# A change to a kernel

A Trainium2 kernel in Tile for eight cores. Each change is traced through the code before it is run; then its result is given, and at the end why.

## The reference

~~~python
import numpy as np
import jax
import jax.numpy as jnp
def _softmax(x, axis=-1):
    return jax.nn.softmax(x, axis=axis)
def _gelu(x):
    return jax.nn.gelu(x, approximate=True)
def _silu(x):
    return jax.nn.silu(x)
def _sigmoid(x):
    return jax.nn.sigmoid(x)
def _layernorm(x, axis=-1, eps=1e-05):
    m = jnp.mean(x, axis=axis, keepdims=True)
    v = jnp.var(x, axis=axis, keepdims=True)
    return (x - m) / jnp.sqrt(v + eps)
def _scatter_add(tgt, idx, src, axis=0):
    return tgt.at[idx].add(src)
def _segment_sum(src, seg, n):
    return jax.ops.segment_sum(src, seg, n)
kernel_name = 'mk_adj_resnorm_d1_adj_r2_4501f5'
def setup_float32(seed: int=0):
    np.random.seed(seed)
    _w = jnp.asarray
    def _rec_inputs():
        import jax
        import jax.numpy as jnp
        _gk = jax.random.key(0)
        x = -9.806e-05 + 1 * jax.random.normal(jax.random.fold_in(_gk, 1), (8192, 128), jnp.float32)
        _w = (1.0 + jnp.arange(8192, dtype=jnp.float32)) ** (-0.5)
        _w = _w / _w.mean()
        _pij = jnp.clip(0.00195312 * _w[:, None] * _w[None, :], 0.0, 1.0)
        _a = jax.random.uniform(jax.random.fold_in(_gk, 2), (8192, 8192)) < _pij
        _af = _a.astype(jnp.float32)
        adj = _af
        return (x, adj)
    x, adj = _rec_inputs()
    def _L0_gnn_setup():
        import jax, jax.numpy as jnp
        import numpy as np
        N, IN, H, C = (2048, 128, 4, 32)
        HC = H * C
        EDGE_P = 0.008
        def _linear_params(key, fan_in, fan_out, bias=True):
            k1, k2 = jax.random.split(key)
            lim = 1.0 / np.sqrt(fan_in)
            W = jax.random.uniform(k1, (fan_in, fan_out), jnp.float32, -lim, lim)
            if not bias:
                return W
            b = jax.random.uniform(k2, (fan_out,), jnp.float32, -lim, lim)
            return (W, b)
        def _transformer_conv(x, adj, Wq, bq, Wk, bk, Wv, bv, Ws, bs, Wb):
            n = x.shape[0]
            q = (x @ Wq + bq).reshape(n, H, C)
            k = (x @ Wk + bk).reshape(n, H, C)
            v = (x @ Wv + bv).reshape(n, H, C)
            attn = jnp.einsum('nhc,mhc->hnm', q, k) / np.float32(np.sqrt(C))
            mask = adj == 0.0
            neg = jnp.where(mask[None], -jnp.inf, attn)
            m = jnp.max(neg, axis=-1, keepdims=True)
            all_inf = jnp.isneginf(m)
            e = jnp.where(mask[None], 0.0, jnp.exp(neg - jnp.where(all_inf, 0.0, m)))
            denom = jnp.sum(e, axis=-1, keepdims=True)
            alpha = e / jnp.where(denom == 0.0, 1.0, denom)
            out = jnp.einsum('hnm,mhc->hnc', alpha, v)
            out = jnp.transpose(out, (1, 2, 0)).reshape(n, C * H)
            x_r = x @ Ws + bs
            beta = jax.nn.sigmoid(jnp.concatenate([out, x_r, out - x_r], axis=-1) @ Wb)
            return beta * x_r + (1.0 - beta) * out
        key = jax.random.key(0)
        ks = jax.random.split(key, 7)
        x = jax.random.normal(ks[0], (N, IN), jnp.float32)
        adj = (jax.random.uniform(ks[1], (N, N)) < EDGE_P).astype(jnp.float32)
        Wq, bq = _linear_params(ks[2], IN, HC)
        Wk, bk = _linear_params(ks[3], IN, HC)
        Wv, bv = _linear_params(ks[4], IN, HC)
        Ws, bs = _linear_params(ks[5], IN, HC)
        Wb = _linear_params(ks[6], 3 * HC, 1, bias=False)
        return dict(x=x, adj=adj, Wq=Wq, bq=bq, Wk=Wk, bk=bk, Wv=Wv, bv=bv, Ws=Ws, bs=bs, Wb=Wb)
    _L0_gnn_all = _L0_gnn_setup()
    _L0_gnn_in = {k: v for k, v in _L0_gnn_all.items() if k in ('Wq', 'bq', 'Wk', 'bk', 'Wv', 'bv', 'Ws', 'bs', 'Wb')}
    del _L0_gnn_all
    return {'x': x, 'adj': adj, 'L0_gnn_Wq': _L0_gnn_in['Wq'], 'L0_gnn_bq': _L0_gnn_in['bq'], 'L0_gnn_Wk': _L0_gnn_in['Wk'], 'L0_gnn_bk': _L0_gnn_in['bk'], 'L0_gnn_Wv': _L0_gnn_in['Wv'], 'L0_gnn_bv': _L0_gnn_in['bv'], 'L0_gnn_Ws': _L0_gnn_in['Ws'], 'L0_gnn_bs': _L0_gnn_in['bs'], 'L0_gnn_Wb': _L0_gnn_in['Wb']}
def reference_float32(x, adj, L0_gnn_Wq, L0_gnn_bq, L0_gnn_Wk, L0_gnn_bk, L0_gnn_Wv, L0_gnn_bv, L0_gnn_Ws, L0_gnn_bs, L0_gnn_Wb):
    import jax
    import jax.numpy as jnp
    def _L0_gnn_ref(x, adj, Wq, bq, Wk, bk, Wv, bv, Ws, bs, Wb):
        import jax, jax.numpy as jnp
        import numpy as np
        N, IN, H, C = (2048, 128, 4, 32)
        HC = H * C
        EDGE_P = 0.008
        def _linear_params(key, fan_in, fan_out, bias=True):
            k1, k2 = jax.random.split(key)
            lim = 1.0 / np.sqrt(fan_in)
            W = jax.random.uniform(k1, (fan_in, fan_out), jnp.float32, -lim, lim)
            if not bias:
                return W
            b = jax.random.uniform(k2, (fan_out,), jnp.float32, -lim, lim)
            return (W, b)
        def _transformer_conv(x, adj, Wq, bq, Wk, bk, Wv, bv, Ws, bs, Wb):
            n = x.shape[0]
            q = (x @ Wq + bq).reshape(n, H, C)
            k = (x @ Wk + bk).reshape(n, H, C)
            v = (x @ Wv + bv).reshape(n, H, C)
            attn = jnp.einsum('nhc,mhc->hnm', q, k) / np.float32(np.sqrt(C))
            mask = adj == 0.0
            neg = jnp.where(mask[None], -jnp.inf, attn)
            m = jnp.max(neg, axis=-1, keepdims=True)
            all_inf = jnp.isneginf(m)
            e = jnp.where(mask[None], 0.0, jnp.exp(neg - jnp.where(all_inf, 0.0, m)))
            denom = jnp.sum(e, axis=-1, keepdims=True)
            alpha = e / jnp.where(denom == 0.0, 1.0, denom)
            out = jnp.einsum('hnm,mhc->hnc', alpha, v)
            out = jnp.transpose(out, (1, 2, 0)).reshape(n, C * H)
            x_r = x @ Ws + bs
            beta = jax.nn.sigmoid(jnp.concatenate([out, x_r, out - x_r], axis=-1) @ Wb)
            return beta * x_r + (1.0 - beta) * out
        return _transformer_conv(x, adj, Wq, bq, Wk, bk, Wv, bv, Ws, bs, Wb)
    x = _layernorm(x + _L0_gnn_ref(x, adj, L0_gnn_Wq, L0_gnn_bq, L0_gnn_Wk, L0_gnn_bk, L0_gnn_Wv, L0_gnn_bv, L0_gnn_Ws, L0_gnn_bs, L0_gnn_Wb), axis=-1)
    return x
_drawn_inputs = setup_float32
def setup_float32(seed=0):
    import zlib
    import numpy as np
    out = dict(_drawn_inputs(seed))
    spreads = {}
    factors = {'L0_gnn_bq': 21.456, 'L0_gnn_bk': 64.0}
    for name, (base, spread) in spreads.items():
        noise = np.random.default_rng([zlib.crc32(name.encode()), seed]).standard_normal(out[name].shape)
        drawn = base * np.exp(spread * noise) if base else spread * noise
        out[name] = jnp.asarray(drawn.astype(out[name].dtype))
    for name, factor in factors.items():
        out[name] = (out[name] * factor).astype(out[name].dtype)
    return out
def setup_inputs():
    return {k: jnp.asarray(v).astype(jnp.bfloat16) for k, v in setup_float32(0).items()}
def reference(**inputs):
    out = reference_float32(**{k: v.astype(jnp.float32) for k, v in inputs.items()})
    return jax.tree.map(lambda v: v.astype(jnp.bfloat16), out)
~~~

## The kernel

This version passes the check below.

~~~python
import math
import concourse.bass as bass
import concourse.tile as tile
from concourse import mybir
BF = mybir.dt.bfloat16
F32 = mybir.dt.float32
I32 = mybir.dt.int32
ALU = mybir.AluOpType
ACT = mybir.ActivationFunctionType
AX = mybir.AxisListType
N, D, H, C = 8192, 128, 4, 32
R = N // 8
RT = 64
SCALE = 1.0 / math.sqrt(C)
SAFE = 75.0
A, B, L, M = (64, 2), (32, 1), (64, 4), (32, 2)
ROWS = [
    [[(None, 16)]] * 4,
    [[(None, 16)], [(None, 8), (A, 8)], [(A, 16)], [(B, 16)]],
    [[(None, 12), (A, 4)], [(A, 8), (B, 8)], [(B, 16)], [(L, 16)]],
    [[(None, 8), (A, 8)], [(B, 16)], [(L, 16)], [(L, 16)]],
    [[(None, 8), (A, 8)], [(B, 16)], [(L, 16)], [(M, 16)]],
    [[(None, 4), (A, 12)], [(B, 16)], [(L, 16)], [(M, 16)]],
    [[(None, 4), (A, 4), (B, 8)], [(L, 16)], [(M, 16)], [(M, 16)]],
    [[(None, 4), (A, 4), (B, 8)], [(L, 16)], [(M, 16)], [(M, 16)]],
]
PASSES = [(0, 7), (1, 6), (2, 5), (3, 4)]
def input_shard_spec():
    return {}
def kernel(tc, ins, outs):
    nc = tc.nc
    out = outs[0]
    pid = nc.partition_id()
    x, adj = ins["x"], ins["adj"]
    x_own = x[:, :].rearrange("(r c) f -> c r f", c=8)[bass.ds(pid, 1)]
    adj_own = adj[:, :].rearrange("(r c) m -> c r m", c=8)[bass.ds(pid, 1)]
    PS = bass.MemoryType.PSUM
    with tc.tile_pool(name="const", bufs=1) as cp:
        W = {}
        xoT = cp.tile([128, 1, R], BF, name="xoT")
        K = cp.tile([128, 64, 128], BF, name="K")
        xT = K[:].rearrange("p (o b) f -> p o (b f)", o=1)
        def load_x(i):
            nc.sync.dma_start_transpose(out=xT[:, :, i * 1024 : (i + 1) * 1024], in_=x[i * 1024 : (i + 1) * 1024, :])
        load_x(0)
        bvb4 = cp.tile([128, 8, 2, C], BF, name="bvb4")
        bvf = bvb4[:].rearrange("p (b h) k c -> p b (h k c)", b=4)
        bq = cp.tile([128, 1], BF, name="bq")
        for k in ("Wq", "Wk", "Wv"):
            W[k] = cp.tile([128, 128], BF, name=k)
            nc.scalar.dma_start(out=W[k][:], in_=ins["L0_gnn_" + k][:, :])
            if k == "Wq":
                nc.scalar.dma_start(out=bq[:], in_=ins["L0_gnn_bq"][:].rearrange("(p o) -> p o", o=1))
        nc.gpsimd.dma_start(
            out=bvf[:, 0, :], in_=ins["L0_gnn_bv"][:].rearrange("(o p) -> o p", o=1).broadcast_to([128, 128])
        )
        kT = cp.tile([128, N], BF, name="kT")
        qT = cp.tile([128, R], BF, name="qT")
        Q = cp.tile([128, H, R], BF, name="Q")
        nc.vector.memset(Q[:], 0.0)
        V = cp.tile([128, 64, 2, 96], BF, name="V")
        nc.gpsimd.memset(V[:, 0:16, :, 32:64], 1.0)
        iot = cp.tile([128, 128], F32, name="iot")
        nc.gpsimd.iota(iot[:], pattern=[[1, 128]], base=0, channel_multiplier=-1, allow_small_or_imprecise_dtypes=True)
        ident = cp.tile([128, 128], F32, name="ident")
        tri = cp.tile([128, 128], BF, name="tri")
        onesm = cp.tile([128, 128], BF, name="onesm")
        nc.gpsimd.tensor_copy(out=bvf[:, 1:4, :], in_=bvf[:, 0:1, :].broadcast_to([128, 3, 128]))
        nc.gpsimd.memset(V[:, 16:32, :, 32:64], 1.0)
        vals = cp.tile([128, 448], BF, name="vals")
        vals32 = cp.tile([128, 448], BF, name="vals32")
        nc.gpsimd.memset(vals32[:], 0.0)
        nc.gpsimd.memset(vals[:], 0.0)
        slots = cp.tile([128, 1, 64, 2], BF, name="slots")
        nc.gpsimd.iota(slots[:, 0], pattern=[[1, 64], [0, 2]], base=1, channel_multiplier=0, allow_small_or_imprecise_dtypes=True)
        VS = [cp.tile([128, 4, 2, 96], BF, name=f"VS{i}") for i in range(9)]
        xo = cp.tile([128, 8, 128], BF, name="xo")
        xrh = cp.tile([128, 8, 128], F32, name="xrh")
        base = cp.tile([128, 8, 128], F32, name="base")
        c23 = cp.tile([128, 8], F32, name="c23")
        w13 = cp.tile([128, 1, 128], F32, name="w13")
        mhalf = cp.tile([128, 8], F32, name="mhalf")
        vcol = {32: 0, 64: 0}
        def epilogue(nat, ts, fs, where, quick=False):
            nt = len(ts)
            sl = slice(ts[0], ts[-1] + 1, ts[1] - ts[0] if nt > 1 else 1)
            rec = fs.tile([128, nt, H], F32, name="rec")
            o = fs.tile([128, nt, C, H], F32, name="o")
            nc.vector.tensor_scalar(
                out=rec[:].rearrange("p t (a k) -> p t a k", k=2),
                in0=nat[:, :, :, 32:96].rearrange("p t a (k c) -> p t a k c", k=2)[:, :, :, :, 0],
                scalar1=1e-36, scalar2=None, op0=ALU.max,
            )
            nc.vector.reciprocal(out=rec[:], in_=rec[:])
            for k in range(2):
                nc.vector.tensor_tensor(
                    out=o[:].rearrange("p t c (a k) -> p t a c k", k=2)[:, :, :, :, k],
                    in0=nat[:, :, :, 96 * k : 96 * k + 32],
                    in1=rec[:].rearrange("p t (a k o) -> p t a k o", k=2, o=1)[:, :, :, k, :].broadcast_to([128, nt, 2, C]),
                    op=ALU.mult,
                )
            of = o[:].rearrange("p t c h -> p t (c h)")
            t1 = fs.tile([128, nt, 128], F32, name="t1")
            y = fs.tile([128, nt, 128], F32, name="y")
            lg = fs.tile([128, nt], F32, name="lg")
            for i in range(nt):
                nc.vector.scalar_tensor_tensor(
                    out=t1[:, i, :], in0=of[:, i, :], scalar=1.0, in1=w13[:, 0, :], op0=ALU.mult, op1=ALU.mult,
                    accum_out=lg[:, i : i + 1],
                )
            th = fs.tile([128, nt], F32, name="th")
            for i, t in enumerate(ts):
                nc.scalar.activation(
                    out=th[:, i : i + 1], in_=lg[:, i : i + 1], func=ACT.Tanh, scale=0.5, bias=c23[:, t : t + 1]
                )
            nc.vector.scalar_tensor_tensor(out=t1[:], in0=of, scalar=-0.5, in1=xrh[:, sl, :], op0=ALU.mult, op1=ALU.add)
            nc.vector.scalar_tensor_tensor(out=y[:], in0=of, scalar=0.5, in1=base[:, sl, :], op0=ALU.mult, op1=ALU.add)
            yield
            mv = fs.tile([128, nt, nc.vector.BN_AGGR_DIM], F32, name="mv")
            st = fs.tile([128, nt, nc.vector.BN_STATS_DIM], F32, name="st")
            rs = fs.tile([128, nt], F32, name="rs")
            for i in range(nt):
                nc.vector.scalar_tensor_tensor(
                    out=y[:, i, :], in0=t1[:, i, :], scalar=th[:, i : i + 1], in1=y[:, i, :], op0=ALU.mult, op1=ALU.add
                )
            for i in range(nt):
                nc.vector.bn_stats(out=st[:, i, :], in_=y[:, i, :])
            for i in range(nt):
                nc.vector.bn_aggr(out=mv[:, i, :], in_=st[:, i, :])
            nc.vector.tensor_scalar(out=rs[:], in0=mv[:, :, 1], scalar1=1e-5, scalar2=None, op0=ALU.add)
            nc.gpsimd.tensor_tensor(out=rs[:], in0=rs[:], in1=mhalf[:, 0:nt], op=ALU.pow)
            yield
            if not quick:
                yield
                yield
            for i, t in enumerate(ts):
                nc.vector.tensor_scalar(
                    out=where(t), in0=y[:, i, :], scalar1=mv[:, i, 0:1], scalar2=rs[:, i : i + 1],
                    op0=ALU.subtract, op1=ALU.mult,
                )
        with tc.tile_pool(name="sp", bufs=2, space=PS) as sp, tc.tile_pool(name="kb", bufs=1, space=PS) as kb, tc.tile_pool(
            name="vb", bufs=1, space=PS
        ) as vb, tc.tile_pool(name="mb", bufs=1, space=PS) as mb, tc.tile_pool(name="ap", bufs=1, space=PS) as ap, tc.tile_pool(
            name="adjp", bufs=13
        ) as jp, tc.tile_pool(name="ep", bufs=7) as ep, tc.tile_pool(name="gp", bufs=2) as gpool, tc.tile_pool(
            name="fs", bufs=1
        ) as fs:
            def col2(out, lhsT, rhs, start, stop):
                for i in range(2):
                    nc.tensor.matmul(
                        out(i), lhsT=lhsT(i), rhs=rhs(i), start=start, stop=stop, tile_position=(0, 64 * i)
                    )
            def col4(out, lhsT, rhs, start, stop):
                for i in range(4):
                    nc.tensor.matmul(
                        out(i), lhsT=lhsT(i), rhs=rhs(i), start=start, stop=stop, tile_position=(0, 32 * i)
                    )
            def values(v):
                v = v.rearrange("p b h f -> p (b h) f")
                return v.rearrange("p a (k c) -> p a k c", c=32)[:, :, 0:3:2, :]
            def own_rows(t, eng):
                eng.tensor_copy(
                    out=xoT[:, :, t * 128 : (t + 1) * 128],
                    in_=xT[:, 0, t * 1024 : (t + 1) * 1024].rearrange("p (r c) -> p c r", c=8)[:, bass.ds(pid, 1), :],
                )
            def project_q(c0, c1, eng):
                p = mb.tile([128, 512], F32, name="m")
                col2(
                    lambda c: p[64 * c : 64 * c + 64, 0 : c1 - c0], lambda c: W["Wq"][:, 64 * c : 64 * c + 64],
                    lambda c: xoT[:, 0, c0:c1], True, True,
                )
                if c0 == 0:
                    for h in range(H):
                        hs = slice(32 * h, 32 * h + 32)
                        nc.vector.tensor_scalar(
                            out=Q[hs, h, c0:c1], in0=p[hs, 0 : c1 - c0], scalar1=bq[hs], scalar2=None, op0=ALU.add
                        )
                nc.vector.tensor_scalar(out=qT[:, c0:c1], in0=p[:, 0 : c1 - c0], scalar1=bq[:], scalar2=None, op0=ALU.add)
                for h in range(H if c0 else 0):
                    eng.tensor_copy(out=Q[32 * h : 32 * h + 32, h, c0:c1], in_=qT[32 * h : 32 * h + 32, c0:c1])
            def late_consts():
                for v in VS:
                    nc.gpsimd.memset(v[:, :, :, 32:64], 1.0)
                nc.gpsimd.memset(mhalf[:], -0.5)
                W["Ws"] = cp.tile([128, 128], BF, name="Ws")
                nc.gpsimd.dma_start(out=W["Ws"][:], in_=ins["L0_gnn_Ws"][:, :])
                nc.gpsimd.dma_start(
                    out=bsb[:, 0, :], in_=ins["L0_gnn_bs"][:].rearrange("(o p) -> o p", o=1).broadcast_to([128, 128])
                )
                nc.gpsimd.dma_start(
                    out=wb[:], in_=ins["L0_gnn_Wb"][:, :].rearrange("(a f) o -> o a f", a=3).broadcast_to([128, 3, 128])
                )
            bsb = cp.tile([128, 1, 128], BF, name="bsb")
            bsh = cp.tile([128, 1, 128], F32, name="bsh")
            wb = cp.tile([128, 3, 128], BF, name="wb")
            w23 = cp.tile([128, 1, 128], F32, name="w23")
            def skip_path(i):
                if i == 0:
                    nc.gpsimd.tensor_scalar(out=bsh[:], in0=bsb[:], scalar1=0.5, scalar2=None, op0=ALU.mult)
                    nc.gpsimd.tensor_tensor(out=w13[:, 0, :], in0=wb[:, 0, :], in1=wb[:, 2, :], op=ALU.add)
                    nc.gpsimd.tensor_tensor(out=w23[:, 0, :], in0=wb[:, 1, :], in1=wb[:, 2, :], op=ALU.subtract)
                p = mb.tile([128, 2, 128], F32, name="m")
                for j in range(2):
                    t = 2 * i + j
                    col2(
                        lambda c: p[64 * c : 64 * c + 64, j, :],
                        lambda c: xoT[:, 0, t * 128 + 64 * c : t * 128 + 64 * c + 64], lambda c: W["Ws"][:], True, True,
                    )
                ts = slice(2 * i, 2 * i + 2)
                nc.vector.scalar_tensor_tensor(
                    out=xrh[:, ts, :], in0=p[:], scalar=0.5, in1=bsh[:].broadcast_to([128, 2, 128]), op0=ALU.mult, op1=ALU.add
                )
                nc.gpsimd.tensor_tensor(out=base[:, ts, :], in0=xrh[:, ts, :], in1=xo[:, ts, :], op=ALU.add)
                def sums():
                    pr = fs.tile([128, 2, 128], F32, name="t1")
                    for t in range(2 * i, 2 * i + 2):
                        nc.vector.scalar_tensor_tensor(
                            out=pr[:, 0, :], in0=xrh[:, t, :], scalar=1.0, in1=w23[:, 0, :], op0=ALU.mult, op1=ALU.mult,
                            accum_out=c23[:, t : t + 1],
                        )
                return sums
            def project(i):
                p = kb.tile([128, 512], F32, name="k")
                col2(
                    lambda c: p[64 * c : 64 * c + 64, :], lambda c: W["Wk"][:, 64 * c : 64 * c + 64],
                    lambda c: xT[:, 0, i * 512 : (i + 1) * 512], True, True,
                )
                nc.scalar.copy(out=kT[:, i * 512 : (i + 1) * 512], in_=p[:])
                p2 = vb.tile([128, 4, 128], F32, name="v")
                for j in range(4):
                    b = 4 * i + j
                    col2(
                        lambda c: p2[64 * c : 64 * c + 64, j, :],
                        lambda c: xT[:, 0, b * 128 + 64 * c : b * 128 + 64 * c + 64], lambda c: W["Wv"][:], True, True,
                    )
                nc.vector.tensor_tensor(
                    out=values(V[:, 4 * i : 4 * i + 4]), in0=p2[:].rearrange("p b (h k c) -> p (b h) k c", h=2, k=2),
                    in1=bvb4[:], op=ALU.add,
                )
                if i % 4 == 3:
                    g = i // 4
                    nc.sync.dma_start_transpose(
                        out=K[:, 16 * g : 16 * g + 16, :], in_=kT[:, g * 2048 : (g + 1) * 2048]
                    )
            def load(t, g):
                at = jp.tile([128, 16, 128], BF, name="at")
                nc.sync.dma_start_transpose(
                    out=at[:], in_=adj_own[0][t * 128 : (t + 1) * 128, g * 2048 : (g + 1) * 2048]
                )
                return at
            def pin(ins):
                tc.keep_in_program_order(ins)
            def dense_mask(at, nb):
                pin(nc.vector.tensor_scalar(
                    out=at[:, 0:nb, :], in0=at[:, 0:nb, :], scalar1=0.0, scalar2=None, op0=ALU.not_equal
                ))
            def flags(at, b0, nb):
                T = nb * 2
                fi = gpool.tile([128, 32], I32, name="fi", bufs=4)
                pin(nc.vector.tensor_reduce(
                    out=fi[:, 0:T].rearrange("p (b k) -> p b k", k=2),
                    in_=at[:, b0 : b0 + nb, :].bitcast(I32).rearrange("p b (k w) -> p b k w", k=2),
                    axis=AX.X, op=ALU.max, apply_absolute_value=True,
                ))
                f = gpool.tile([128, 32], BF, name="f", bufs=4)
                with tc.high_priority(offset=200):
                    nc.vector.tensor_scalar(out=f[:, 0:T], in0=fi[:, 0:T], scalar1=0, scalar2=None, op0=ALU.not_equal)
                return f
            def prefix(f, nb, cls, ps):
                Cs, Ww = cls
                T = nb * 2
                fw = f[:, 0:T].rearrange("p (w j k) -> p w j k", j=Ww, k=2)
                pw = ps[:, 0:T].rearrange("p (w j k) -> p w j k", j=Ww, k=2)
                col2(
                    lambda i: ps[64 * i : 64 * i + 64, 0:T], lambda i: tri[:, 64 * i : 64 * i + 64],
                    lambda i: f[:, 0:T], True, Ww == 1,
                )
                for d in range(1, Ww):
                    col2(
                        lambda i: pw[64 * i : 64 * i + 64, :, d:, :], lambda i: onesm[:, 0:64],
                        lambda i: fw[:, :, 0 : Ww - d, :], False, d == Ww - 1,
                    )
            def selectors(ps, f, nb, cls):
                Cs, Ww = cls
                T = nb * 2
                vt = vals if Cs == 64 else vals32
                c0 = vcol[Cs]
                vcol[Cs] += T
                val = vt[:, c0 : c0 + T]
                with tc.high_priority(offset=150):
                    nc.vector.tensor_tensor(out=val, in0=ps[:, 0:T], in1=f[:, 0:T], op=ALU.mult)
                    sel = gpool.tile([128, 2048], BF, name="sel", bufs=6)
                    sv = sel[:, 0 : Cs * T].rearrange("p (b c k) -> p b c k", c=Cs, k=2)
                    nc.vector.tensor_tensor(
                        out=sv, in0=slots[:, :, 0:Cs, :].broadcast_to([128, nb, Cs, 2]),
                        in1=val.rearrange("p (b o k) -> p b o k", o=1, k=2).broadcast_to([128, nb, Cs, 2]),
                        op=ALU.is_equal,
                    )
                return sv
            nvs = [0]
            def gather(cgs, ahead):
                n = len(cgs)
                kp = kb.tile([128, 512], F32, name="k")
                vp = vb.tile([128, 4, 128], F32, name="v")
                mp = mb.tile([128, 512], F32, name="m")
                for ci, (sv, sb, at, ab, gb, (Cs, Ww)) in enumerate(cgs):
                    for w in range(128 // Cs):
                        for j in range(Ww):
                            bi = w * Ww + j
                            base = ci * 256 + w * Cs * 2
                            col2(
                                lambda i: kp[64 * i : 64 * i + 64, base : base + Cs * 2],
                                lambda i: K[:, gb + bi, 64 * i : 64 * i + 64],
                                lambda i: sv[:, sb + bi].rearrange("p c k -> p (c k)"), j == 0, j == Ww - 1,
                            )
                for dst in range(2):
                    for ci, (sv, sb, at, ab, gb, (Cs, Ww)) in enumerate(cgs):
                        col = col2 if Cs == 64 else col4
                        for k in range(2):
                            c = 2 * ci + k
                            for j in range(Ww):
                                def lhs(i):
                                    return sv[:, sb + i * Ww + j, :, k]
                                if dst == 0:
                                    col(
                                        lambda i: vp[Cs * i : Cs * i + Cs, c, :], lhs,
                                        lambda i: values(V[:, gb + i * Ww + j : gb + i * Ww + j + 1])[:, :], j == 0, j == Ww - 1,
                                    )
                                else:
                                    col(
                                        lambda i: mp[Cs * i : Cs * i + Cs, c * RT : (c + 1) * RT], lhs,
                                        lambda i: at[:, ab + i * Ww + j, k * RT : (k + 1) * RT],
                                        j == 0, j == Ww - 1,
                                    )
                ahead(mp)
                ks = gpool.tile([128, 4, 128], BF, name="ks", bufs=4)
                for i in range(n):
                    W_ = 128 // cgs[i][5][0]
                    nc.scalar.copy(
                        out=ks[:, 2 * i : 2 * i + 2, :].rearrange("p k (w s) -> p w k s", w=W_),
                        in_=kp[:, 256 * i : 256 * i + 256].rearrange("p (w s k) -> p w k s", w=W_, k=2),
                    )
                vs = VS[nvs[0] % len(VS)]
                nvs[0] += 1
                vo, vi = values(vs[:, 0 : 2 * n]), vp[:, 0 : 2 * n, :].rearrange("p c (h k v) -> p (c h) k v", h=2, k=2)
                with tc.high_priority(offset=100):
                    if True:
                        nc.scalar.copy(out=vo, in_=vi)
                    else:
                        nc.vector.tensor_copy(out=vo, in_=vi)
                    msk = gpool.tile([128, 256], BF, name="msk", bufs=6)
                    nc.vector.tensor_scalar(
                        out=msk[:, 0 : n * 128], in0=mp[:, 0 : n * 128], scalar1=0.0, scalar2=None, op0=ALU.not_equal
                    )
                return ks, vs, msk
            work = []
            for pi, pair in enumerate(PASSES):
                dense, comp = [], []
                for side, t in enumerate(pair):
                    cur = {k: [] for k in (A, B, L, M)}
                    for g, segs in enumerate(ROWS[t]):
                        b0 = 0
                        for cls, nb in segs:
                            if cls is None:
                                for b in range(b0, b0 + nb, 2):
                                    dense.append((g, side, ("D", t, side, g, b)))
                            else:
                                per = 128 // cls[0] * cls[1]
                                for off in range(0, nb, per):
                                    cur[cls].append((g, b0, off, cls))
                                    if len(cur[cls]) == 2:
                                        comp.append((g, side, ("C", t, side, cur[cls])))
                                        cur[cls] = []
                            b0 += nb
                    left = [c for k in (A, B, L, M) for c in cur[k]]
                    for i in range(0, len(left), 2):
                        comp.append((max(c[0] for c in left[i : i + 2]), side, ("C", t, side, left[i : i + 2])))
                dense = [z[2] for z in sorted(dense, key=lambda z: z[:2] if pi else z[1::-1])]
                comp = [z[2] for z in sorted(comp, key=lambda z: z[0])]
                lead = 30 if pi == 0 else 1
                close = 4 if pi == 3 else 0
                merged, rest, di = dense[:lead], dense[lead : len(dense) - close], 0
                for i, c in enumerate(comp):
                    upto = min(i + 1, len(rest))
                    merged += rest[di:upto]
                    di = upto
                    merged.append(c)
                merged += rest[di:]
                for i, st in enumerate(merged):
                    work.append((pi, st, i == 0, i == len(merged) - 1))
                if close:
                    end = dense[len(dense) - close :]
                    assert all(st[2] == 1 for st in end)
                    for i, st in enumerate(end):
                        work.append((4, st, i == 0, i == close - 1))
            nW = len(work)
            at_of, sel_of = {}, {}
            seq = []
            def keys(w):
                st = work[w][1]
                return [(st[1], st[3])] if st[0] == "D" else [(st[1], c[0]) for c in st[3]]
            for w in range(nW):
                for k in keys(w):
                    if k not in seq:
                        seq.append(k)
            cols = {c: sum(2 * nb for k in seq for cls, nb in ROWS[k[0]][k[1]] if cls and cls[0] == c) for c in (32, 64)}
            assert cols[32] <= vals32.shape[1] and cols[64] <= vals.shape[1], cols
            def get_at(key):
                if key not in at_of:
                    at_of[key] = load(*key)
                return at_of[key]
            prj = [0]
            def need_blocks(w):
                hi = 0
                for v in range(min(w, nW - 1) + 1):
                    st = work[v][1]
                    hi = max(hi, st[3] * 16 + st[4] + 2 if st[0] == "D" else max(c[0] for c in st[3]) * 16 + 16)
                while prj[0] * 4 < hi:
                    project(prj[0])
                    prj[0] += 1
            need = []
            for w in range(nW):
                need.append(max([seq.index(k) for k in keys(w)] + need[-1:]))
            nf, nt_ = [0], [0]
            fl_of = {}
            def comp_segs(key):
                b0 = 0
                for cls, nb in ROWS[key[0]][key[1]]:
                    yield cls, b0, nb
                    b0 += nb
            def stage_flags(upto):
                while nf[0] < min(upto + 1, len(seq)):
                    key = seq[nf[0]]
                    nf[0] += 1
                    at = get_at(key)
                    for cls, b0, nb in comp_segs(key):
                        if cls is None:
                            dense_mask(at, nb)
                        else:
                            fl_of[key + (b0,)] = flags(at, b0, nb)
            def stage_prefix(upto, ps):
                c0 = 256
                while nt_[0] < min(upto + 1, nf[0]):
                    key = seq[nt_[0]]
                    nt_[0] += 1
                    for cls, b0, nb in comp_segs(key):
                        if cls is not None:
                            assert c0 + 2 * nb <= 512
                            prefix(fl_of[key + (b0,)], nb, cls, ps[:, c0 : c0 + 2 * nb])
                            todo.append((ps[:, c0 : c0 + 2 * nb], key + (b0,), nb, cls))
                            c0 += 2 * nb
            def stage_select():
                for ps, k, nb, cls in todo:
                    sel_of[k] = selectors(ps, fl_of[k], nb, cls)
                todo.clear()
            todo = []
            gat, ems, accs = {}, {}, {}
            def stage_gather(w, upto):
                st = work[w][1] if w < nW else "-"
                if st[0] != "C" and nt_[0] < min(upto + 1, nf[0]):
                    stage_prefix(upto, mb.tile([128, 512], F32, name="m"))
                if st[0] == "C":
                    t = st[1]
                    gat[w] = gather(
                        [
                            (sel_of[(t, g, b0)], off, at_of[(t, g)], b0 + off, g * 16 + b0 + off, cls)
                            for g, b0, off, cls in st[3]
                        ],
                        lambda mp: stage_prefix(upto, mp),
                    )
                stage_select()
            on_pool, now, free = [], 0.0, 14.0
            for w in range(nW):
                st = work[w][1]
                n = 2 if st[0] == "D" else len(st[3])
                now += 0.95 if st[0] == "D" else n / 2 * {A: 2.4, B: 1.9, L: 2.9, M: 1.5}[st[3][0][3]]
                on_pool.append(free <= now + (0.6 if st[0] == "C" else 0.3) and w < nW - 8)
                if on_pool[w]:
                    free = max(free, now) + 1.05 * n
            def stage_scores(w):
                st = work[w][1]
                t = st[1]
                ps = sp.tile([128, 1024], F32, name="s")
                e = ep.tile([128, 1024], BF, name="e")
                n = 4
                if st[0] == "D":
                    p4 = ps[:].rearrange("p (h c) -> p h c", h=H)
                    for bi in range(2):
                        b = st[3] * 16 + st[4] + bi
                        for hp in range(2):
                            col2(
                                lambda i: p4[64 * i : 64 * i + 64, 2 * hp : 2 * hp + 2, bi * 128 : (bi + 1) * 128],
                                lambda i: kT[:, b * 128 + 64 * i : b * 128 + 64 * i + 64],
                                lambda i: Q[:, 2 * hp : 2 * hp + 2, t * 128 : (t + 1) * 128], True, True,
                            )
                    m = at_of[(t, st[3])][:, st[4] : st[4] + 2, :].rearrange("p b r -> p (b r)")
                    m = m.rearrange("p (o c) -> p o c", o=1).broadcast_to([128, H, 256])
                    ev = e[:].rearrange("p (h c) -> p h c", h=H)
                else:
                    ks, vs, msk = gat[w]
                    n = 2 * len(st[3])
                    for c in range(n):
                        r0 = t * 128 + (c % 2) * RT
                        col2(
                            lambda i: ps[64 * i : 64 * i + 64, c * 256 : (c + 1) * 256].rearrange("p (h r) -> p h r", h=H),
                            lambda i: ks[:, c, 64 * i : 64 * i + 64],
                            lambda i: Q[:, :, r0 : r0 + RT], True, True,
                        )
                    m = msk[:, 0 : n * RT].rearrange("p (c o r) -> p c o r", c=n, o=1).broadcast_to([128, n, H, RT])
                    ev = e[:, 0 : n * 256].rearrange("p (c h r) -> p c h r", c=n, h=H)
                nc.scalar.activation(out=e[:, 0 : n * 256], in_=ps[:, 0 : n * 256], func=ACT.Exp, scale=SCALE)
                (nc.gpsimd if on_pool[w] else nc.vector).tensor_tensor(out=ev, in0=ev, in1=m, op=ALU.mult)
                ems[w] = ev
            def stage_av(w):
                pi, st, first, last = work[w]
                if first:
                    if pi < 4:
                        accs[pi] = ap.tile([128, 2, 256], F32, name="acc")
                    else:
                        accs[pi] = kb.tile([128, 2, 256], F32, name="k")
                acc, em, side = accs[pi], ems[w], st[2]
                if st[0] == "D":
                    segs = [(0, 128, V[:, st[3] * 16 + st[4] + bi], em[:, :, bi * 128 : (bi + 1) * 128]) for bi in range(2)]
                else:
                    vs = gat[w][1]
                    segs = [((c % 2) * RT, RT, vs[:, c], em[:, c]) for c in range(2 * len(st[3]))]
                for i, (a, n, v, r) in enumerate(segs):
                    a += side * 128
                    for hp in range(2):
                        col2(
                            lambda k: acc[64 * k : 64 * k + 64, hp, a : a + n], lambda k: v[:, hp, 32 * k : 32 * k + 64],
                            lambda k: r[:, 2 * hp + k, :], first and i == 0 and hp == 0,
                            last and i == len(segs) - 1 and hp == 1,
                        )
                return last
            def finish_pass(pi):
                sides = {3: [0], 4: [1]}.get(pi, [0, 1])
                with tc.high_priority(offset=200):
                    for t in (0, 1) if pi < 4 else ():
                        oTs[t] = fs.tile([128, 2, 128], F32, name=f"oT{t}")
                        nc.scalar.copy(out=oTs[t][:], in_=accs[pi][:, :, t * 128 : (t + 1) * 128])
                    if pi == 4:
                        nc.vector.tensor_tensor(out=oTs[1][:], in0=accs[4][:, :, 128:256], in1=oTs[1][:], op=ALU.add)
                yield
                if pi < 3:
                    yield
                if pi < 4:
                    nat = vb.tile([128, 2, 2, 128], F32, name="v")
                else:
                    nat = mb.tile([128, 2, 2, 128], F32, name="m")
                for i, t in enumerate(sides):
                    for a in range(2):
                        nc.tensor.transpose(out=nat[:, i, a, :], in_=oTs[t][:, a, :], identity=ident[:])
                natS = nat
                if pi < 3:
                    natS = fs.tile([128, 2, 2, 128], F32, name="natS")
                    nc.scalar.copy(out=natS[:], in_=nat[:])
                    yield
                ts = [PASSES[min(pi, 3)][t] for t in sides]
                yield from epilogue(natS[:, 0 : len(ts)], ts, fs, place, pi >= 3)
            oTs = {}
            def guard():
                mx = fs.tile([128, 2], F32, name="mx")
                for i in range(2):
                    p = mb.tile([128, 512], F32, name="m")
                    col2(
                        lambda c: p[64 * c : 64 * c + 64, :], lambda c: W["Wk"][:, 64 * c : 64 * c + 64],
                        lambda c: xoT[:, 0, i * 512 : (i + 1) * 512], True, True,
                    )
                    nc.vector.tensor_reduce(out=mx[:, i : i + 1], in_=p[:], axis=AX.X, op=ALU.max, apply_absolute_value=True)
                nc.vector.tensor_reduce(out=gt[:, 1:2], in_=mx[:], axis=AX.X, op=ALU.max)
                nc.vector.tensor_reduce(out=gt[:, 2:3], in_=qT[:], axis=AX.X, op=ALU.max, apply_absolute_value=True)
            def overflow():
                vm = fs.tile([128, 1], F32, name="vm")
                vm2 = fs.tile([128, 2], F32, name="vm2")
                for i, (v, n) in enumerate(((vals, 64), (vals32, 32))):
                    nc.vector.tensor_reduce(out=vm[:], in_=v[:], axis=AX.X, op=ALU.max)
                    nc.vector.tensor_scalar(out=vm2[:, i : i + 1], in0=vm[:], scalar1=float(n), scalar2=None, op0=ALU.is_gt)
                nc.vector.tensor_reduce(out=gt[:, 0:1], in_=vm2[:], axis=AX.X, op=ALU.max)
            gt = cp.tile([128, 32], BF, name="gt")
            nc.gpsimd.memset(gt[:], 0.0)
            head = cp.tile([128, 8, 128], BF, name="head")
            everyG = cp.tile([128, 8, 32], BF, name="everyG")
            def exchange(*pairs):
                with tc.collective(replica_groups=[list(range(8))], shared_outs=[d for d, _ in pairs], sems=1) as cc:
                    (recv,) = cc.sems
                    for dst, src in pairs:
                        cc.remote_dma_broadcast_einops(dst, src, remote_sem=recv, repeat="R p f -> S p R f")
                    cc.wait_inc(recv, 16 * len(pairs), acquire=[d for d, _ in pairs])
            def landing(n):
                got = [gpool.tile([128, 2048], BF, name="sel", bufs=6) for _ in range(n)]
                return [g[:, 1024 * i : 1024 * i + 1024].rearrange("p (r f) -> p r f", r=8) for g in got for i in range(2)]
            def place(t):
                return head[:, 2 * t if t < 4 else 2 * (7 - t) + 1, :]
            def store(t, ex, eng):
                eng.dma_start(
                    out=out[t * 1024 : (t + 1) * 1024, :].rearrange("(p r) f -> p r f", r=8), in_=ex
                )
            GL, LAG = 3, 5
            load_x(1)
            get_at(seq[0])
            nc.vector.memset(onesm[:], 1.0)
            nc.vector.tensor_scalar(out=ident[:], in0=iot[:], scalar1=0.0, scalar2=None, op0=ALU.is_equal)
            nc.vector.tensor_scalar(out=tri[:], in0=iot[:], scalar1=0.0, scalar2=None, op0=ALU.is_ge)
            load_x(2)
            get_at(seq[1])
            load_x(3)
            load_x(4)
            get_at(seq[2])
            for i in range(5, 8):
                load_x(i)
            for i in range(3, 8):
                get_at(seq[i])
            with tc.manual_schedule(engines={mybir.EngineType.PE}), tc.high_priority():
                own_rows(0, nc.vector)
                project_q(0, 128, nc.vector)
                need_blocks(0)
            stage_flags(0)
            live, late, lastgen = [], None, []
            with tc.manual_schedule(engines={mybir.EngineType.PE}):
                for w in range(nW + LAG):
                    if w < nW:
                        need_blocks(min(w + 1 + w // 4, w + GL + 6))
                        stage_gather(w + GL, need[min(w + GL + 2, nW - 1)])
                        stage_flags(need[min(w + GL + (3 if w < 24 else 5), nW - 1)])
                        stage_scores(w)
                    if late:
                        late()
                        late = None
                    for gen in list(live):
                        if next(gen, "end") == "end":
                            live.remove(gen)
                    if w >= LAG and stage_av(w - LAG):
                        gen = finish_pass(work[w - LAG][0])
                        next(gen)
                        live.append(gen)
                        lastgen = lastgen[-1:] + [gen]
                    for k in seq[nf[0] : nf[0] + 2]:
                        get_at(k)
                    if w == 0:
                        nc.gpsimd.memset(V[:, 32:48, :, 32:64], 1.0)
                        nc.gpsimd.memset(V[:, 48:64, :, 32:64], 1.0)
                        late_consts()
                    if w % 2 == 1 and w // 2 < 7:
                        own_rows(w // 2 + 1, nc.gpsimd)
                    if w == 14:
                        project_q(512, 1024, nc.gpsimd)
                    if w == 17:
                        project_q(128, 512, nc.gpsimd)
                    if w == 20:
                        nc.gpsimd.dma_start(out=xo[:], in_=x_own[0].rearrange("(t p) f -> p t f", p=128))
                    if w in (28, 30, 32, 34):
                        late = skip_path(w // 2 - 14)
                    if w == 37:
                        guard()
                    if w == nW - 5:
                        overflow()
                        ex6 = landing(3)
                        exchange((everyG[:], gt[:]), *[(ex6[i], head[:, i, :]) for i in range(6)])
                        for i in range(6):
                            store(i // 2 if i % 2 == 0 else 7 - i // 2, ex6[i], nc.sync)
            ex2 = landing(1)
            for i in range(2):
                for _ in lastgen[i]:
                    pass
                exchange((ex2[i], head[:, 6 + i, :]))
                store(3 + i, ex2[i], nc.scalar if i else nc.sync)
        with tc.tile_pool(name="gd", bufs=1) as gd, tc.tile_pool(name="gps", bufs=1, space=PS) as gps:
            onesf = gd.tile([128, 1], F32, name="onesf")
            nc.vector.memset(onesf[:], 1.0)
            st4 = gd.tile([128, 8], F32, name="st4")
            nc.vector.memset(st4[:], 0.0)
            thr = gd.tile([1, 8], F32, name="thr")
            nc.vector.memset(thr[:], SAFE / SCALE)
            nc.vector.memset(thr[:, 4:5], 0.5)
            mall = gd.tile([128, 3], F32, name="mall")
            nc.vector.tensor_reduce(
                out=mall[:], in_=everyG[:, :, 0:3].rearrange("p r c -> p c r"), axis=AX.X, op=ALU.max
            )
            for h in range(H):
                nc.vector.tensor_tensor(
                    out=st4[32 * h : 32 * h + 32, h : h + 1], in0=mall[32 * h : 32 * h + 32, 1:2],
                    in1=mall[32 * h : 32 * h + 32, 2:3], op=ALU.mult,
                )
            nc.vector.tensor_copy(out=st4[:, 4:5], in_=mall[:, 0:1])
            bp = gps.tile([1, 8], F32, name="bp")
            nc.tensor.matmul(bp[:], lhsT=onesf[:], rhs=st4[:], start=True, stop=True)
            good = gd.tile([1, 8], F32, name="good")
            nc.vector.tensor_tensor(out=good[:], in0=bp[:], in1=thr[:], op=ALU.is_le)
            goodi = gd.tile([1, 1], I32, name="goodi")
            with nc.allow_low_precision(reason="0 or 1"):
                nc.vector.tensor_reduce(out=goodi[:], in_=good[:], axis=AX.X, op=ALU.min)
            flag = nc.values_load(goodi[0:1, 0:1], min_val=0, max_val=1)
            with tc.If(flag < 1):
                with tc.tile_pool(name="fx", bufs=1) as fx:
                    full = fx.tile([128, 8, 128], BF, name="full")
                    exact_rows(tc, nc, adj_own, kT, qT, V, ident, epilogue, full, K[:].rearrange("p b f -> p (b f)"))
                    with tc.tile_pool(name="fy", bufs=1) as fy:
                        every = fy.tile([128, 8, 8, 128], BF, name="every")
                        exchange(*[(every[:, t], full[:, t, :]) for t in range(8)])
                        for t in range(8):
                            store(t, every[:, t], nc.sync)
def exact_rows(tc, nc, adj_own, kT, qT, V, ident, epilogue, fin, an):
    PS = bass.MemoryType.PSUM
    with tc.tile_pool(name="fb", bufs=1) as fb, tc.tile_pool(name="fbp", bufs=2, space=PS) as fp:
        nat = fb.tile([128, 8, 2, 128], F32, name="natf")
        with tc.For_i(0, 8, 1) as i:
            row = i * 128
            nc.sync.dma_start(out=an, in_=adj_own[0][bass.ds(row, 128), :])
            neg = fb.tile([128, N], BF, name="neg")
            nc.vector.tensor_scalar(out=neg[:], in0=an, scalar1=0.0, scalar2=-1e30, op0=ALU.is_equal, op1=ALU.mult)
            nc.vector.tensor_scalar(out=an, in0=an, scalar1=0.0, scalar2=None, op0=ALU.not_equal)
            qt = fb.tile([128, 128], BF, name="qt")
            nc.vector.tensor_copy(out=qt[:], in_=qT[:, bass.ds(row, 128)])
            for h in range(H):
                sm = fb.tile([128, N], F32, name="sm")
                for j in range(N // 512):
                    s = fp.tile([128, 512], F32, name="sf")
                    nc.tensor.matmul(
                        s[:], lhsT=qt[32 * h : 32 * h + 32, :], rhs=kT[32 * h : 32 * h + 32, j * 512 : (j + 1) * 512],
                        start=True, stop=True, tile_position=(32 * h, 0),
                    )
                    nc.vector.tensor_tensor(
                        out=sm[:, j * 512 : (j + 1) * 512], in0=s[:], in1=neg[:, j * 512 : (j + 1) * 512], op=ALU.add
                    )
                mx = fb.tile([128, 1], F32, name="mx")
                nc.vector.tensor_reduce(out=mx[:], in_=sm[:], axis=AX.X, op=ALU.max)
                nc.vector.tensor_scalar(out=sm[:], in0=sm[:], scalar1=mx[:], scalar2=None, op0=ALU.subtract)
                nc.scalar.activation(out=sm[:], in_=sm[:], func=ACT.Exp, scale=SCALE)
                nc.vector.tensor_tensor(out=sm[:], in0=sm[:], in1=an, op=ALU.mult)
                acc = fp.tile([128, 32], F32, name="af")
                for b in range(64):
                    tp = fp.tile([128, 128], F32, name="tp")
                    nc.tensor.transpose(out=tp[:], in_=sm[:, b * 128 : (b + 1) * 128], identity=ident[:])
                    eT = fb.tile([128, 128], BF, name="eT", bufs=2)
                    nc.scalar.copy(out=eT[:], in_=tp[:])
                    nc.tensor.matmul(
                        acc[:], lhsT=eT[:], rhs=V[:, b, h // 2, 64 * (h % 2) : 64 * (h % 2) + 32], start=b == 0, stop=b == 63
                    )
                nc.vector.tensor_copy(
                    out=nat[:, bass.ds(i, 1), h // 2, 96 * (h % 2) : 96 * (h % 2) + 32], in_=acc[:].rearrange("p (o c) -> p o c", o=1)
                )
                nc.vector.tensor_reduce(
                    out=nat[:, bass.ds(i, 1), h // 2, 32 * (h % 2) + 32 : 32 * (h % 2) + 33],
                    in_=sm[:].rearrange("p (o m) -> p o m", o=1), axis=AX.X, op=ALU.add,
                )
        for _ in epilogue(nat[:], list(range(8)), fb, lambda t: fin[:, t, :]):
            pass
~~~

## The check

Each version is built for the chip and then run in the instruction-level simulator with its race detector on. The run must end, and the outputs must be finite and agree with the reference within bounds. A version can fail by a data race, a semaphore race, a deadlock, NaN or inf, wrong values, a read of memory that it has not written, or a refusal by the build. The simulator fills memory that was never written with NaN and refuses most reads of bytes that still belong to an earlier tile. Tile gives a tile its slot at its first write; tiles of one tag take their slots in the order in which the code first writes them, while other ready work may be reordered; a deadlock over slots is found when the kernel is built.

## Change 1, to the kernel above

~~~diff
--- before.py
+++ after.py
@@ -226,6 +226,15 @@
                     lambda c: xT[:, 0, i * 512 : (i + 1) * 512], True, True,
                 )
                 nc.scalar.copy(out=kT[:, i * 512 : (i + 1) * 512], in_=p[:])
+                if i % 4 == 3:
+                    g = i // 4
+                    nc.sync.dma_start_transpose(
+                        out=K[:, 16 * g : 16 * g + 16, :], in_=kT[:, g * 2048 : (g + 1) * 2048]
+                    )
+                unprojected.append(i)
+            unprojected = []
+            def project_v():
+                i = unprojected.pop(0)
                 p2 = vb.tile([128, 4, 128], F32, name="v")
                 for j in range(4):
                     b = 4 * i + j
@@ -237,11 +246,6 @@
                     out=values(V[:, 4 * i : 4 * i + 4]), in0=p2[:].rearrange("p b (h k c) -> p (b h) k c", h=2, k=2),
                     in1=bvb4[:], op=ALU.add,
                 )
-                if i % 4 == 3:
-                    g = i // 4
-                    nc.sync.dma_start_transpose(
-                        out=K[:, 16 * g : 16 * g + 16, :], in_=kT[:, g * 2048 : (g + 1) * 2048]
-                    )
             def load(t, g):
                 at = jp.tile([128, 16, 128], BF, name="at")
                 nc.sync.dma_start_transpose(
@@ -624,6 +628,8 @@
                         stage_gather(w + GL, need[min(w + GL + 2, nW - 1)])
                         stage_flags(need[min(w + GL + (3 if w < 24 else 5), nW - 1)])
                         stage_scores(w)
+                    if unprojected:
+                        project_v()
                     if late:
                         late()
                         late = None
~~~

### Trace

1. Hunks in order.
   - Hunk 1: in `project(i)`, the `dma_start_transpose` from `kT` into `K[:, 16g:16g+16, :]` moves up to right after the `kT` copy. `i` is then queued in `unprojected`. A new `project_v` pops one index and starts the V half (`vb` tag `v`, one slot).
   - Hunk 2: the transpose after the V add is removed.
   - Hunk 3: the main loop calls `project_v()` once per trip, after `stage_scores(w)`.
   - Touched: `K`, `xT`, `kT`, `V`, the `v` PSUM slot, and the order of PE, VectorE and the sync queue.

2. Is `unprojected` defined before its first use? `unprojected = []` runs while the function body is being traced. The first call to `project` is in `need_blocks(0)`, much later. `append` and `pop` mutate the list, so no local rebinding arises. This closes.

3. Does one `project_v` per trip keep up? In pass 0 the sort key `z[1::-1]` is (side, g), and t=0 is fully dense, so work w for w<30 covers blocks 2w and 2w+1.
   - `need_blocks(0)` before the loop gives hi=2, hence `project(0)`. Trip 0 adds none (hi=4) and pops 0.
   - Trip 1: bound 2, hi=6, `project(1)`, pops 1. Trip 2: hi=8, nothing.
   - Trip 3: hi=10, `project(2)`. Trip 4: bound 6, hi=14, `project(3)`, pops 3.
   - Trip 11: bound 14, hi=30, `project(7)`. Trip 17: bound 22, hi=46, `project(11)`.
   - Trip 24: bound 31. Work 30 is the dense pair at blocks 60 and 61, so hi=62 and `project(15)` runs.

   At most one projection occurs per trip, so the list never holds more than one index and drains in the same trip.

4. Is V read before it is written? `stage_av(w - LAG)` reads V blocks 2(w-5) and 2(w-5)+1. Blocks 12 and 13 are read at trip 11 and written at trip 4. Blocks 60 and 61 are read at trip 35 and written at trip 24. The first compressed work, 31, is gathered at trip 28, after trip 24. The denominator columns 32:64 come from memsets that are not altered. No unwritten read; this closes.

5. Can the `v` slot deadlock? `p2` is first written by PE matmuls and released by the VectorE add in the same call. The gathers' `vp` and `finish_pass`'s `nat` come after trip 24. PE waits on a transpose that waits on a ScalarE copy of the earlier K matmul, and none of these waits on `p2`. No cycle; this closes.

6. What does `project_v` read? Its `lhsT` is `xT[:, 0, b * 128 + 64 * c : ...]`. `xT` is no buffer of its own: `xT = K[:].rearrange("p (o b) f -> p o (b f)", o=1)`. So `xT` columns 128b to 128b+127 are exactly the bytes of `K[:, b, :]`. Does the moved transpose overwrite them first?
   - Trip 4, i=3: the K matmul reads `xT` columns 1536..2047, `kT` is filled, and then the transpose writes `K[:, 0:16, :]`, the same bytes as `xT` columns 0..2047.
   - Later in trip 4, `project_v` takes i=3 and reads b=12..15, columns 1536..2047.

   Those bytes now hold key rows. Before the change, the transpose was issued after the four V matmuls, so it had to wait for them as a write after a read.

7. Is the pair ordered, or is it a race? `xT` is a view of tile `K`, and Tile records dependencies in traced order. The later matmul therefore becomes a read after a write and waits for the transposing DMA. There is no race: the wrong contents arrive on every schedule. The bytes are written and finite, so neither NaN nor an unwritten read follows.

8. Which blocks suffer? The same holds at i=7, 11 and 15 (blocks 28..31, 44..47, 60..63). For i=4g..4g+2 the V half runs in an earlier trip than the transpose. So 16 of 64 blocks are wrong: V there is (key block)ᵀ·Wv plus bias in place of x·Wv plus bias.

9. Are the other `xT` readers intact? `own_rows(1)` runs at trip 1 and needs columns 1024..2047, before trip 4's transpose. `own_rows(3)` runs at trip 5, before trip 11's. `own_rows(5)` at trip 9 and `own_rows(7)` at trip 13 precede trips 17 and 24. These close.

10. Does the error show? The bad columns cover nodes 1536..2047, 3584..4095, 5632..6143 and 7680..8191. A row has on the order of ten to twenty edges, so many rows put a sizeable share of their softmax weight there. The large query bias can concentrate that weight on a few neighbours. The error in `out` passes through the gate and the layernorm into the outputs, well above bf16 rounding. The guard tests only score size and slot overflow, so the exact path does not run, and it would read the same V.

11. Weighing: names, slots and write-before-read all close. The certain fault is the transpose into `K` placed ahead of the last V projection of each group, which reads the aliased `xT`. The forecast is finite but wrong outputs.

Verdict before the run: it gives wrong values (chance of passing: 3 in 100).

### Result

The version gave wrong values.

~~~text
AssertionError: relative error 5.252709e-02 > 2e-2
assert 0.0525270864215625 < 0.02
~~~

## Trying a fix

Steps 6 to 8 found this fault: for i = 3, 7, 11 and 15 `project_v` reads overwritten `xT`. It shows as relative error 5.252709e-02 against the bound 2e-2. The K transpose must follow the group's last V matmuls, as step 6 says it did before.

~~~diff
--- before.py
+++ after.py
@@ -227,9 +227,4 @@
                 )
                 nc.scalar.copy(out=kT[:, i * 512 : (i + 1) * 512], in_=p[:])
-                if i % 4 == 3:
-                    g = i // 4
-                    nc.sync.dma_start_transpose(
-                        out=K[:, 16 * g : 16 * g + 16, :], in_=kT[:, g * 2048 : (g + 1) * 2048]
-                    )
                 unprojected.append(i)
             unprojected = []
@@ -247,4 +242,9 @@
                     in1=bvb4[:], op=ALU.add,
                 )
+                if i % 4 == 3:
+                    g = i // 4
+                    nc.sync.dma_start_transpose(
+                        out=K[:, 16 * g : 16 * g + 16, :], in_=kT[:, g * 2048 : (g + 1) * 2048]
+                    )
             def load(t, g):
                 at = jp.tile([128, 16, 128], BF, name="at")
~~~

The first-in, first-out list makes all four V projections of a group precede its transpose, while V stays deferred. The last transpose is traced in trip 24, before the first gather reads `K` in trip 28. By then at most about ten `at` tiles are requested against 13 slots, so a load ahead of it on the sync queue needs no late release. No memory is added. The remaining risk is an unforeseen scheduling cycle. Chance of passing: 91 in 100.

The patched version passed the check.

The pass confirms that the late transpose cures the fault; both hunks are one move, and the patched version was not run on a chip. The transpose now waits for the group's last V projection, traced after `stage_gather`, `stage_flags` and `stage_scores` of the trip, so the earlier issue is given up. The deferred V half stays. The pass does not measure the forecast's "about ten" tiles.

## Why change 1 failed

The deciding rule is that Tile takes dependencies in traced order and sees `xT` and `K` as one tile. A read traced after the overwriting DMA is ordered behind it; one traced before it holds the DMA back. The rule comes from the view in the code and from Tile's tracking. Before the change, `project` traced the eight V matmuls of each `i` (four `col2` calls of two) ahead of the transpose, and that order protected them. A chip would be harmed too: the program itself asks for the wrong operand.

The trace in hindsight. The forecast before the run of the change was right. Step 6 decided it, by finding that `xT` is a view of `K`; step 7 correctly ruled out a race. Step 4's timing holds: "gathered at trip 28" matches work 31 at w + GL with GL = 3. Step 9 stands: `guard`, which it does not list, reads `xoT` and not `xT`. One count in step 6 is false: its "four V matmuls" are four `col2` calls of two matmuls each, so eight; the conclusion does not change. Step 3's pace, one projection per trip at most, also matters for the patched version: each transpose is still traced in trip 4, 11, 17 or 24, ahead of the first gather.

To carry over. When a change moves a write or postpones a read, check whether the two buffers are views of one tile; a read traced after the overwriting write, by an engine or a DMA, is ordered behind it and gets the new contents without any race report.
